# Layer with two routed gated feed-forward halves around chunked gated linear attention

A Trainium2 kernel in raw Bass, and a series of changes to it. Each change is traced through the code, then its result is given.

The kernel takes 2048 tokens in four blocks of 512 and puts each block through `ffn`, `attn` and a second `ffn`, with `x_res` holding the residual. In each feed-forward phase 22 chunks run: the tensor engine forms the gate in `GB`, the up projection in `UB` and a routing mask in `SB_`, the scalar and vector engines combine them into `t2`, and `down` accumulates into `YB`. Weights stream through two-slot buffers and are split into a high and a low float32r part, so that three matmuls stand for one float32 product. Attention works in sub-chunks of 64 tokens, with `state` carried from one to the next and `carry` passing it between the two blocks of a sequence. Every engine has its own instruction stream, and only counting semaphores such as `g_free`, `us_free`, `gu_prod` and `upd_ok` order one engine against another.

## The inputs

The reference program's inputs, by name, type and shape:

~~~text
L0_attn_x: float32 [2, 1024, 512]
L0_attn_Wq: float32 [512, 512]
L0_attn_Wk: float32 [512, 512]
L0_attn_Wv: float32 [512, 256]
L0_attn_Wgk1: float32 [512, 16]
L0_attn_Wgk2: float32 [16, 512]
L0_attn_bgk2: float32 [512]
L0_attn_Wg: float32 [512, 256]
L0_attn_Wnorm: float32 [64]
L0_attn_Wo: float32 [256, 512]
L0_ffn_gate_w: float32 [64, 512]
L0_ffn_mask_up_w: float32 [8, 512, 8]
L0_ffn_gate_proj_w: float32 [8, 352, 512]
L0_ffn_up_proj_w: float32 [8, 352, 512]
L0_ffn_down_proj_w: float32 [8, 512, 352]
L0_ffn_inv_map: int32 [8, 8]
~~~

## The kernel

This version passes the check below.

~~~python
from contextlib import ExitStack
import numpy as np
import concourse.bass as bass
from concourse import mybir
ALU = mybir.AluOpType
ACT = mybir.ActivationFunctionType
AX = mybir.AxisListType
F32 = mybir.dt.float32
F32R = mybir.dt.float32r
I32 = mybir.dt.int32
P = 128
TOK = 2048
SEQ = 1024
D = 512
KC = D // P
NB = 512
BLOCKS = TOK // NB
BPS = SEQ // NB
NT = NB // P
E = 64
G = 8
GS = E // G
I = 352
HALF = G * I // 2 // P
CH = 2 * HALF
GW = 2 * P * KC
TOPK = 8
H = 4
DV = 64
LOW = 16
CK = 64
NCK = NB // CK
EPS = 1e-5
SCALE = float(P) ** -0.5
NORM = 1.0 / 16.0
CREDIT = 2
AT_SLABS = H + 2
GU_BLOCK = 2 * CH + AT_SLABS
GU_AT = CH
GU_F2 = CH + AT_SLABS
R_STEPS = 22
A_STEPS = 68
def build(nc, x, wgu, wdn, wat, w_gate, w_mup, w_gk1, w_gk2, bgk, wnorm, wo, inv, c_id, c_mask, c_reset, c_iota, out):
    with ExitStack() as ctx:
        def sb(name, shape, dt=F32):
            return ctx.enter_context(nc.sbuf_tensor(name, shape, dt))
        def sem(name):
            return ctx.enter_context(nc.semaphore(name))
        raw_gu = sb("raw_gu", [P, 2, GW])
        raw_d = sb("raw_d", [P, 2, D])
        gu_hi = sb("gu_hi", [P, 2, GW], F32R)
        gu_lo = sb("gu_lo", [P, 2, GW], F32R)
        d_hi = sb("d_hi", [P, 2, D], F32R)
        d_lo = sb("d_lo", [P, 2, D], F32R)
        x_in = sb("x_in", [P, NT, D])
        x_res = sb("x_res", [P, NT, D])
        xn = sb("xn", [P, NT, D])
        x_hi = sb("x_hi", [P, KC, NB], F32R)
        x_lo = sb("x_lo", [P, KC, NB], F32R)
        m_all = sb("m_all", [P, 2, HALF, 2 * P])
        mask = sb("mask", [P, HALF, P])
        m_st = sb("m_st", [P, 2, 2 * P], F32R)
        mask_st = sb("mask_st", [P, 2, P], F32R)
        softT = sb("softT", [P, 2, NB], F32R)
        flatT = sb("flatT", [P, NB], F32R)
        a_hi = sb("a_hi", [P, 2, NB], F32R)
        a_lo = sb("a_lo", [P, 2, NB], F32R)
        tmp = sb("tmp", [P, 6, NB])
        wo_hi = sb("wo_hi", [P, 2, D], F32R)
        wo_lo = sb("wo_lo", [P, 2, D], F32R)
        gate_s = sb("gate_s", [P, KC, 2 * E], F32R)
        k1_hi = sb("k1_hi", [P, KC, LOW], F32R)
        k1_lo = sb("k1_lo", [P, KC, LOW], F32R)
        mup_hi = sb("mup_hi", [P, 2, KC, P], F32R)
        mup_lo = sb("mup_lo", [P, 2, KC, P], F32R)
        gk2_s = sb("gk2_s", [LOW, D])
        bias = sb("bias", [P, H])
        wn = sb("wn", [P, DV])
        ident = sb("ident", [P, P])
        reset = sb("reset", [P, NB])
        perm = sb("perm", [E, E])
        perm_i = sb("perm_i", [E, E], I32)
        perm_w = sb("perm_w", [E, E])
        iota = sb("iota", [E, 1])
        stats = sb("stats", [P, NT, 6])
        mv = sb("mv", [P, NT, 2])
        ve = sb("ve", [P, NT])
        rstd = sb("rstd", [P, NT])
        mhalf = sb("mhalf", [P, 16])
        r_m = sb("r_m", [P, NT * G])
        r_s = sb("r_s", [P, NT * G])
        top = sb("top", [P, NT, TOPK])
        qe = sb("qe", [P, H, NB])
        k2 = sb("k2", [P, H, NB])
        k2t = sb("k2t", [P, H, NT, P])
        scm = sb("scm", [P, H, NT, P])
        vt = sb("vt", [P, NT, H * DV])
        gt = sb("gt", [P, NT, H * DV])
        dec = sb("dec", [P, H, NCK])
        state = sb("state", [P, NCK, H, DV])
        carry = sb("carry", [P, 2, H * DV])
        ms = sb("ms", [P, 16])
        rr = sb("rr", [P, 16])
        sig, t1, t2 = tmp[:, 0, :], tmp[:, 1, :], tmp[:, 2, :]
        m_raw, m_top = tmp[:, 3, 0:2 * P], tmp[:, 3, 2 * P:4 * P]
        route = tmp[:, 0:3, :].rearrange("p a b -> p (a b)").rearrange("p (t c) -> p t c", t=NT)
        w_eT = tmp[0:E, 3, :]
        kd = xn
        r_a, r_b, r_c = (k2[:, i, 0:NT * E].rearrange("p (t e) -> p t e", t=NT) for i in range(3))
        z1s = k2t[0:LOW, 0, :, :].rearrange("p t c -> p (t c)")
        o_sb = k2[:, 0:2, :].rearrange("p a b -> p (a b)")
        o_w = k2[:, 2:4, :].rearrange("p a b -> p (a b)")
        o_g = tmp[:, 0:2, :].rearrange("p a b -> p (a b)")
        og_hi, og_lo = a_hi, a_lo
        lsp, mn, bc, df, eb, enb = (tmp[:, i, :] for i in range(6))
        bank = [ctx.enter_context(nc.psum_tensor(f"bank{i}", [P, NB], F32)) for i in range(8)]
        YB, GB, UB, SB_, XB = bank[0:4], bank[4], bank[5], bank[6], bank[7]
        ld_const = sem("ld_const")
        ld_mup = sem("ld_mup")
        ld_x = sem("ld_x")
        st_out = sem("st_out")
        gu_in = [sem(f"gu_in{i}") for i in range(2)]
        d_in = [sem(f"d_in{i}") for i in range(2)]
        gu_hi_ok, gu_lo_ok = sem("gu_hi_ok"), sem("gu_lo_ok")
        d_hi_ok, d_lo_ok = sem("d_hi_ok"), sem("d_lo_ok")
        gu_used, d_used = sem("gu_used"), sem("d_used")
        pool_init, carry_zero = sem("pool_init"), sem("carry_zero")
        setup_hi, setup_lo = sem("setup_hi"), sem("setup_lo")
        perm_ok = sem("perm_ok")
        stats_ok, mv_ok, rstd_ok, xn_ok = sem("stats_ok"), sem("mv_ok"), sem("rstd_ok"), sem("xn_ok")
        ve_ok = sem("ve_ok")
        xT_ok, x_hi_ok, x_lo_ok = sem("xT_ok"), sem("x_hi_ok"), sem("x_lo_ok")
        logit_ok, logit_cp, exp_ok, wT_ok, wT_cp, flat_ok, sexp_ok, routeT_ok, route_cp = (
            sem(n) for n in ("logit_ok", "logit_cp", "exp_ok", "wT_ok", "wT_cp", "flat_ok", "sexp_ok", "routeT_ok", "route_cp"))
        rstep = sem("rstep")
        m_mm, m_masked, m_top_ok, m_ok, staged = (sem(n) for n in ("m_mm", "m_masked", "m_top_ok", "m_ok", "staged"))
        g_ok, u_ok, g_free, gu_prod, us_free, a_hi_ok, a_lo_ok = (
            sem(n) for n in ("g_ok", "u_ok", "g_free", "gu_prod", "us_free", "a_hi_ok", "a_lo_ok"))
        x_ok = sem("x_ok")
        z1_ok, z1_cp, z_ok, q_ok, lsp_a, lsp_e, lsp_ok, eb_ok, enb_ok, ed_ok = (
            sem(n) for n in ("z1_ok", "z1_cp", "z_ok", "q_ok", "lsp_a", "lsp_e", "lsp_ok", "eb_ok", "enb_ok", "ed_ok"))
        astep = sem("astep")
        vg_ok, v_cp, k2T_ok, k2_cp, sc_ok, sc_cp, sc_mask, upd_ok, o_ok, o_cp, rms_v, rms_ok, sg_ok = (
            sem(n) for n in ("vg_ok", "v_cp", "k2T_ok", "k2_cp", "sc_ok", "sc_cp", "sc_mask", "upd_ok", "o_ok", "o_cp", "rms_v", "rms_ok", "sg_ok"))
        waited = sem("waited")
        ogT_ok, og_hi_ok, og_lo_ok, wo_ok = (sem(n) for n in ("ogT_ok", "og_hi_ok", "og_lo_ok", "wo_ok"))
        x_t = x.rearrange("(b t p) d -> b p t d", p=P, t=NT)
        out_t = out.rearrange("(b t p) d -> b p t d", p=P, t=NT)
        N_CONST = 10
        def wait(eng, s, v):
            if not (isinstance(v, int) and v <= 0):
                eng.wait_ge(s, v)
        def mup_copies(half):
            m = k2[:, 1, 0:KC * E].rearrange("p (k h e) -> p k h e", k=KC, h=2)[:, :, half, :]
            return m.unsqueeze(2).broadcast_to([P, KC, 4, E // 2])
        def update(h, c):
            col = (h % 2) * NB // 2 + (c // 2) * DV
            return ((GB, UB), (SB_, XB))[h // 2][c % 2][:, col:col + DV]
        def settled(eng):
            eng.sem_inc(waited, 1)
        def gu_at(t, off, i):
            return t * GU_BLOCK + off + i
        block = ctx.enter_context(nc.Block())
        @block.sync
        def _(sp):
            def slab(t, off, i, half, src):
                sp.wait_ge(gu_lo_ok, gu_at(t, off, i) + 1)
                sp.dma_start(raw_gu[:, half, :], src).then_inc(gu_in[half], 16)
            def dslab(n, half, src):
                sp.wait_ge(d_lo_ok, n + 1)
                sp.dma_start(raw_d[:, half, :], src).then_inc(d_in[half], 16)
            def ffn(t, ph):
                off = GU_F2 if ph else 0
                with sp.Fori(0, HALF) as j:
                    for half in range(2):
                        slab(t, off, j * 2 + half, half, wgu[half, j])
                        dslab((t * 2 + ph) * CH + j * 2 + half, half, wdn[half, j])
            def attn(t):
                for s in range(AT_SLABS):
                    slab(t, GU_AT, s, s % 2, wat[s])
            def blk(t, more):
                ffn(t, 0)
                attn(t)
                if more:
                    sp.wait_ge(x_ok, t * 3 + 1)
                    sp.dma_start(x_in[:], x_t[t + 1]).then_inc(ld_x, 16)
                ffn(t, 1)
            sp.dma_start(x_in[:], x_t[0]).then_inc(ld_x, 16)
            sp.dma_start(ident[:], c_id).then_inc(ld_const, 16)
            sp.dma_start(mask[:].rearrange("p a b -> p (a b)"), c_mask).then_inc(ld_const, 16)
            sp.dma_start(reset[:], c_reset).then_inc(ld_const, 16)
            sp.dma_start(iota[:], c_iota).then_inc(ld_const, 16)
            sp.dma_start(gk2_s[:], w_gk2).then_inc(ld_const, 16)
            sp.dma_start(bias[:], bgk).then_inc(ld_const, 16)
            sp.dma_start(wn[:], wnorm.partition_broadcast(P)).then_inc(ld_const, 16)
            sp.dma_start(perm_i[:], inv.partition_broadcast(E)).then_inc(ld_const, 16)
            sp.dma_start(k2[:, 0, :].rearrange("p (k e) -> p k e", k=KC)[:, :, 0:E], w_gate).then_inc(ld_const, 16)
            sp.dma_start(k2[:, 0, :].rearrange("p (k e) -> p k e", k=KC)[:, :, E:E + LOW], w_gk1).then_inc(ld_const, 16)
            sp.dma_start(k2[:, 1, 0:KC * E].rearrange("p (k e) -> p k e", k=KC), w_mup).then_inc(ld_mup, 16)
            sp.dma_start(k2[:, 2:4, :], wo).then_inc(ld_mup, 16)
            blk(0, True)
            with sp.Fori(1, BLOCKS - 1) as t:
                blk(t, True)
            blk(BLOCKS - 1, False)
        @block.gpsimd
        def _(pool):
            nc.gpsimd.memset(mhalf[:], -0.5).then_inc(pool_init, 1)
            nc.gpsimd.memset(carry[:], 0.0).then_inc(carry_zero, 1)
            nc.gpsimd.memset(scm[:], 0.0).then_inc(pool_init, 1)
            def rstd_of(r):
                pool.wait_ge(mv_ok, r + 1)
                settled(pool)
                nc.gpsimd.tensor_scalar(ve[:], mv[:, :, 1], EPS, None, ALU.add).then_inc(ve_ok, 1)
                pool.wait_ge(ve_ok, r + 1)
                nc.gpsimd.tensor_tensor(rstd[:], ve[:], mhalf[:, 0:NT], ALU.pow).then_inc(rstd_ok, 1)
            def ffn(t, ph, first):
                off = GU_F2 if ph else 0
                n0 = (t * 2 + ph) * CH
                rstd_of(t * 3 + 2 * ph)
                with pool.Fori(0, HALF) as j:
                    for half in range(2):
                        pool.wait_ge(gu_used, gu_at(t, off, j * 2 + half) + 1)
                        if first:
                            pool.wait_ge(m_ok, j * 2 + half + 1)
                        nc.gpsimd.tensor_copy(m_st[:, half, :], m_all[:, half, j, :])
                        nc.gpsimd.tensor_copy(mask_st[:, half, :], mask[:, j, :]).then_inc(staged, 1)
            def attn(t):
                rstd_of(t * 3 + 1)
                for h in range(H):
                    pool.wait_ge(sc_cp, t * H + h + 1)
                    settled(pool)
                    nc.gpsimd.affine_select(out=scm[:, h, :, :], in_=scm[:, h, :, :], compare_op=ALU.is_ge, fill=0.0,
                                            base=0, pattern=[[0, NT], [1, P]], channel_multiplier=-1).then_inc(sc_mask, 1)
                pool.wait_ge(rms_v, t * 2 + 2)
                nc.gpsimd.tensor_tensor(rr[:], ms[:], mhalf[:], ALU.pow).then_inc(rms_ok, 1)
            def blk(t, first):
                ffn(t, 0, first)
                attn(t)
                ffn(t, 1, False)
                pool.wait_ge(x_ok, t * 3 + 3)
                pool.dma_start(out_t[t], x_res[:]).then_inc(st_out, 16)
            pool.wait_ge(ld_const, 16 * N_CONST)
            blk(0, True)
            with pool.Fori(1, BLOCKS) as t:
                blk(t, False)
            pool.wait_ge(st_out, 16 * BLOCKS)
        @block.scalar
        def _(act):
            def copy(dst, src):
                return nc.scalar.activation(dst, src, ACT.Copy)
            def gu(t, off, j, half):
                act.wait_ge(gu_in[half], (t * (GU_BLOCK // 2) + off // 2 + j + 1) * 16)
                act.wait_ge(gu_used, gu_at(t, off, j * 2 + half) + 1)
                copy(gu_hi[:, half, :], raw_gu[:, half, :]).then_inc(gu_hi_ok, 1)
            def dn(t, ph, j, half):
                n = (t * 2 + ph) * CH + j * 2 + half
                act.wait_ge(d_in[half], ((t * 2 + ph) * HALF + j + 1) * 16)
                act.wait_ge(d_used, n + 1)
                copy(d_hi[:, half, :], raw_d[:, half, :]).then_inc(d_hi_ok, 1)
            def ln(r):
                for i in range(NT):
                    act.wait_ge(xT_ok, r * NT + i + 1)
                    copy(x_hi[:, :, i * P:(i + 1) * P], YB[i][:].rearrange("p (k c) -> p k c", k=KC)).then_inc(x_hi_ok, 1)
            def router(p):
                act.wait_ge(logit_ok, p + 1)
                copy(r_a[:], XB[:].rearrange("p (t c) -> p t c", t=NT)[:, :, 0:E]).then_inc(logit_cp, 1)
                act.wait_ge(rstep, p * R_STEPS + 3)
                nc.scalar.activation(r_b[:], r_b[:], ACT.Exp).then_inc(exp_ok, 1)
                act.wait_ge(wT_ok, p + 1)
                copy(w_eT, GB[0:E, :]).then_inc(wT_cp, 1)
                act.wait_ge(rstep, p * R_STEPS + 14)
                nc.scalar.activation(r_b[:], r_b[:], ACT.Exp).then_inc(sexp_ok, 1)
                for i in range(3):
                    act.wait_ge(routeT_ok, p * 3 + i + 1)
                    dst = softT[:, i, :] if i < 2 else flatT[:]
                    copy(dst, YB[i][:]).then_inc(route_cp, 1)
            def chunk(t, ph, j, half, last, first):
                off = GU_F2 if ph else 0
                n = (t * 2 + ph) * CH + j * 2 + half
                if half == 0:
                    gu(t, off, j, 1)
                elif not last:
                    gu(t, off, j + 1, 0)
                dn(t, ph, j, half)
                if first:
                    act.wait_ge(m_masked, n + 1)
                    copy(m_top.bitcast(F32R), m_raw).then_inc(m_top_ok, 1)
                act.wait_ge(g_ok, n + 1)
                act.wait_ge(gu_prod, n + 1)
                nc.scalar.activation(sig, GB[:], ACT.Silu).then_inc(g_free, 1)
                act.wait_ge(us_free, n + 1)
                act.wait_ge(d_used, n + 1)
                copy(a_hi[:, half, :], t2).then_inc(a_hi_ok, 1)
            def ffn(t, ph, first):
                ln(t * 3 + 2 * ph)
                router(t * 2 + ph)
                gu(t, GU_F2 if ph else 0, 0, 0)
                with act.Fori(0, HALF - 1) as j:
                    for half in range(2):
                        chunk(t, ph, j, half, False, first)
                for half in range(2):
                    chunk(t, ph, HALF - 1, half, True, first)
            def attn(t):
                ln(t * 3 + 1)
                act.wait_ge(z1_ok, t + 1)
                copy(z1s[:], XB[0:LOW, :]).then_inc(z1_cp, 1)
                for h in range(H):
                    gu(t, GU_AT, h // 2, h % 2)
                    act.wait_ge(astep, t * A_STEPS + 7 * h + 1)
                    nc.scalar.activation(lsp, YB[h % 2][:], ACT.Abs, bias=bias[:, h:h + 1]).then_inc(lsp_a, 1)
                    act.wait_ge(lsp_a, t * H + h + 1)
                    nc.scalar.activation(lsp, lsp, ACT.Exp, scale=-1.0).then_inc(lsp_e, 1)
                    act.wait_ge(lsp_e, t * H + h + 1)
                    nc.scalar.activation(lsp, lsp, ACT.Ln, bias=1.0).then_inc(lsp_ok, 1)
                    act.wait_ge(astep, t * A_STEPS + 7 * h + 3)
                    nc.scalar.activation(eb, bc, ACT.Exp, scale=NORM).then_inc(eb_ok, 1)
                    nc.scalar.activation(enb, bc, ACT.Exp, scale=-NORM).then_inc(enb_ok, 1)
                    act.wait_ge(astep, t * A_STEPS + 7 * h + 4)
                    nc.scalar.activation(df, df, ACT.Exp, scale=NORM).then_inc(ed_ok, 1)
                for s in range(2):
                    gu(t, GU_AT, H // 2, s)
                for i in range(NT):
                    if i < NT - 1:
                        act.wait_ge(vg_ok, t * (NT - 1) + i + 1)
                    else:
                        act.wait_ge(gu_used, gu_at(t, GU_AT, AT_SLABS) + CREDIT)
                    b = (SB_, XB)[i % 2]
                    copy(vt[:, i, :], b[:, 0:H * DV])
                    copy(gt[:, i, :], b[:, H * DV:]).then_inc(v_cp, 1)
                for h in range(H):
                    act.wait_ge(k2T_ok, t * H + h + 1)
                    copy(k2t[:, h, :, :], YB[h % 2][:].rearrange("p (t c) -> p t c", t=NT)).then_inc(k2_cp, 1)
                    act.wait_ge(sc_ok, t * H + h + 1)
                    if h == 0:
                        act.wait_ge(pool_init, 2)
                    b = YB[2 + h % 2][:].rearrange("p (t c) -> p t c", t=NT)
                    copy(scm[0:CK, h, :, 0:CK], b[0:CK, :, 0:CK])
                    copy(scm[CK:P, h, :, CK:P], b[CK:P, :, CK:P]).then_inc(sc_cp, 1)
                nc.scalar.activation(o_g, gt[:].rearrange("p t c -> p (t c)"), ACT.Exp, scale=-1.0).then_inc(sg_ok, 1)
                for i in range(2):
                    act.wait_ge(o_ok, t * 2 + i + 1)
                    copy(o_sb[:, i * NB:(i + 1) * NB], (SB_, XB)[i][:]).then_inc(o_cp, 1)
                for i in range(2):
                    act.wait_ge(ogT_ok, t * 2 + i + 1)
                    copy(og_hi[:, i, :], YB[i][:]).then_inc(og_hi_ok, 1)
            def blk(t, first):
                ffn(t, 0, first)
                attn(t)
                ffn(t, 1, False)
            act.wait_ge(ld_const, 16 * N_CONST)
            raw = k2[:, 0, :].rearrange("p (k e) -> p k e", k=KC)
            copy(gate_s[:, :, 0:E], raw[:, :, 0:E])
            copy(k1_hi[:], raw[:, :, E:E + LOW])
            act.wait_ge(ld_mup, 32)
            for half in range(2):
                copy(mup_hi[:, half, :, :].rearrange("p k (r e) -> p k r e", r=4), mup_copies(half))
            copy(wo_hi[:], k2[:, 2:4, :]).then_inc(setup_hi, 1)
            blk(0, True)
            with act.Fori(1, BLOCKS) as t:
                blk(t, False)
        @block.vector
        def _(dve):
            def tt(dst, a, b, op):
                return nc.vector.tensor_tensor(dst, a, b, op)
            def gu(t, off, j, half):
                dve.wait_ge(gu_hi_ok, gu_at(t, off, j * 2 + half) + 1)
                tt(gu_lo[:, half, :], raw_gu[:, half, :], gu_hi[:, half, :].bitcast(F32), ALU.subtract).then_inc(gu_lo_ok, 1)
            def dn(t, ph, j, half):
                dve.wait_ge(d_hi_ok, (t * 2 + ph) * CH + j * 2 + half + 1)
                tt(d_lo[:, half, :], raw_d[:, half, :], d_hi[:, half, :].bitcast(F32), ALU.subtract).then_inc(d_lo_ok, 1)
            def ln(r, src, t):
                if src is x_in:
                    dve.wait_ge(ld_x, (t + 1) * 16)
                for i in range(NT):
                    last = nc.vector.bn_stats(stats[:, i, :], src[:, i, :])
                last.then_inc(stats_ok, 1)
                dve.wait_ge(stats_ok, r + 1)
                settled(dve)
                for i in range(NT):
                    last = nc.vector.bn_aggr(mv[:, i, :], stats[:, i, :])
                last.then_inc(mv_ok, 1)
                dve.wait_ge(mv_ok, r + 1)
                dve.wait_ge(rstd_ok, r + 1)
                for i in range(NT):
                    nc.vector.tensor_scalar(xn[:, i, :], src[:, i, :], mv[:, i, 0:1], rstd[:, i:i + 1],
                                            ALU.subtract, ALU.mult).then_inc(xn_ok, 1)
                for i in range(NT):
                    dve.wait_ge(x_hi_ok, r * NT + i + 1)
                    tt(x_lo[:, :, i * P:(i + 1) * P], YB[i][:].rearrange("p (k c) -> p k c", k=KC),
                       x_hi[:, :, i * P:(i + 1) * P].bitcast(F32), ALU.subtract).then_inc(x_lo_ok, 1)
            def chain(s, base):
                n = [0]
                def step(ins, alone=False):
                    n[0] += 1
                    ins.then_inc(s, 1)
                    dve.wait_ge(s, base + n[0])
                    if alone:
                        settled(dve)
                return step, n
            def bcast(ap, n):
                return ap.unsqueeze(len(ap.shape)).broadcast_to(list(ap.shape) + [n])
            def router(p):
                step, n = chain(rstep, p * R_STEPS)
                r_g = [v[:].rearrange("p t (g s) -> p (t g) s", g=G) for v in (r_a, r_b, r_c)]
                mx, sm = r_m[:, 0:NT], r_s[:, 0:NT]
                dve.wait_ge(logit_cp, p + 1)
                step(tt(r_a[:], XB[:].rearrange("p (t c) -> p t c", t=NT)[:, :, E:2 * E], r_a[:], ALU.add))
                step(nc.vector.tensor_reduce(mx, r_a[:], AX.X, ALU.max))
                step(tt(r_b[:], r_a[:], bcast(mx, E), ALU.subtract))
                dve.wait_ge(exp_ok, p + 1)
                step(nc.vector.tensor_reduce(sm, r_b[:], AX.X, ALU.add))
                step(nc.vector.reciprocal(sm, sm))
                step(tt(r_a[:], r_b[:], bcast(sm, E), ALU.mult), True)
                for i in range(NT):
                    last = nc.vector.max(top[:, i, :], r_a[:, i, :])
                step(last, True)
                for i in range(NT):
                    last = nc.vector.match_replace(r_b[:, i, :], top[:, i, :], r_a[:, i, :], 0.0)
                step(last)
                step(tt(r_c[:], r_a[:], r_b[:], ALU.subtract))
                dve.wait_ge(flat_ok, p + 1)
                step(nc.vector.tensor_copy(r_c[:], UB[:, 0:NT * E].rearrange("p (t e) -> p t e", t=NT)))
                step(nc.vector.tensor_scalar(r_a[:], r_c[:], 0.0, -1e9, ALU.is_equal, ALU.mult))
                step(tt(r_a[:], r_a[:], r_c[:], ALU.add))
                step(nc.vector.tensor_reduce(r_m[:], r_g[0], AX.X, ALU.max))
                step(tt(r_g[1], r_g[0], bcast(r_m[:], GS), ALU.subtract))
                dve.wait_ge(sexp_ok, p + 1)
                step(nc.vector.tensor_reduce(r_s[:], r_g[1], AX.X, ALU.add))
                step(nc.vector.reciprocal(r_s[:], r_s[:]))
                step(tt(r_g[0], r_g[1], bcast(r_s[:], GS), ALU.mult))
                HE = E // 2
                soft = r_a[:].rearrange("p t (h e) -> p t h e", h=2)
                flat = r_c[:].rearrange("p t (h e) -> p t h e", h=2)
                rs = route[:, :, 0:2 * P].rearrange("p t (h c) -> p t h c", h=2)
                rf = route[:, :, 2 * P:3 * P].rearrange("p t (h c) -> p t h c", h=2)
                step(nc.vector.tensor_copy(rs[:, :, :, 0:HE].bitcast(F32R), soft))
                step(tt(rs[:, :, :, HE:2 * HE], soft, rs[:, :, :, 0:HE], ALU.subtract))
                step(nc.vector.tensor_copy(rs[:, :, :, 2 * HE:4 * HE], rs[:, :, :, 0:2 * HE]))
                step(nc.vector.tensor_copy(rf[:, :, :, 0:HE].bitcast(F32R), flat))
                step(tt(rf[:, :, :, HE:2 * HE], flat, rf[:, :, :, 0:HE], ALU.subtract))
                assert n[0] == R_STEPS, n
            def chunk(t, ph, j, half, last, first):
                off = GU_F2 if ph else 0
                n = (t * 2 + ph) * CH + j * 2 + half
                if half == 0:
                    gu(t, off, j, 1)
                elif not last:
                    gu(t, off, j + 1, 0)
                dn(t, ph, j, half)
                if first:
                    dve.wait_ge(m_mm, n + 1)
                    mb = mask[:, j, :].unsqueeze(1).broadcast_to([P, 2, P])
                    tt(m_raw.rearrange("p (a c) -> p a c", a=2), XB[:, 0:2 * P].rearrange("p (a c) -> p a c", a=2),
                       mb, ALU.mult).then_inc(m_masked, 1)
                    dve.wait_ge(m_top_ok, n + 1)
                    nc.vector.tensor_copy(m_all[0:E, half, j, :], m_top[0:E, :])
                    tt(m_all[E:P, half, j, :], m_raw[E:P, :], m_top[E:P, :], ALU.subtract).then_inc(m_ok, 1)
                dve.wait_ge(g_free, n + 1)
                dve.wait_ge(u_ok, n + 1)
                tt(t1, UB[:], sig, ALU.mult).then_inc(gu_prod, 1)
                dve.wait_ge(gu_prod, n + 2)
                dve.wait_ge(gu_used, gu_at(t, off, j * 2 + half) + 1 + CREDIT)
                tt(t2, SB_[:], t1, ALU.mult).then_inc(us_free, 1)
                dve.wait_ge(us_free, n + 1)
                dve.wait_ge(a_hi_ok, n + 1)
                tt(a_lo[:, half, :], t2, a_hi[:, half, :].bitcast(F32), ALU.subtract).then_inc(a_lo_ok, 1)
            def ffn(t, ph, first):
                src = x_res if ph else x_in
                ln(t * 3 + 2 * ph, src, t)
                router(t * 2 + ph)
                gu(t, GU_F2 if ph else 0, 0, 0)
                with dve.Fori(0, HALF - 1) as j:
                    for half in range(2):
                        chunk(t, ph, j, half, False, first)
                for half in range(2):
                    chunk(t, ph, HALF - 1, half, True, first)
                dve.wait_ge(d_used, (t * 2 + ph + 1) * CH + CREDIT)
                if not ph:
                    wait(dve, st_out, t * 16)
                for i in range(NT):
                    last = nc.vector.scalar_tensor_tensor(x_res[:, i, :], YB[i][:], 0.5, src[:, i, :], ALU.mult, ALU.add)
                last.then_inc(x_ok, 1)
                dve.wait_ge(x_ok, t * 3 + 2 * ph + 1)
            def attn(t):
                ln(t * 3 + 1, x_res, t)
                step, n = chain(astep, t * A_STEPS)
                for h in range(H):
                    gu(t, GU_AT, h // 2, h % 2)
                    dve.wait_ge(z_ok, t * H + h + 1)
                    step(nc.vector.tensor_scalar(mn, YB[h % 2][:], bias[:, h:h + 1], 0.0, ALU.add, ALU.min))
                    dve.wait_ge(lsp_ok, t * H + h + 1)
                    step(tt(mn, mn, lsp, ALU.subtract))
                    step(nc.vector.tensor_tensor_scan(bc, reset[:], mn, 0.0, ALU.mult, ALU.add))
                    b3 = bc.rearrange("p (c s) -> p c s", s=CK)
                    step(tt(df.rearrange("p (c s) -> p c s", s=CK), b3[:, :, CK - 1:CK].broadcast_to([P, NCK, CK]), b3, ALU.subtract))
                    dve.wait_ge(q_ok, t * H + h + 1)
                    dve.wait_ge(eb_ok, t * H + h + 1)
                    nc.vector.scalar_tensor_tensor(qe[:, h, :], YB[2 + h % 2][:], SCALE, eb, ALU.mult, ALU.mult)
                    step(nc.vector.tensor_copy(dec[:, h, :], eb.rearrange("p (c s) -> p c s", s=CK)[:, :, CK - 1]))
                    dve.wait_ge(gu_used, gu_at(t, GU_AT, h) + 1 + CREDIT)
                    dve.wait_ge(enb_ok, t * H + h + 1)
                    kb = (GB, UB)[h % 2]
                    step(tt(kd[:, h, :], kb[:], enb, ALU.mult))
                    dve.wait_ge(ed_ok, t * H + h + 1)
                    step(tt(k2[:, h, :], kb[:], df, ALU.mult))
                for s in range(2):
                    gu(t, GU_AT, H // 2, s)
                if isinstance(t, int):
                    slot = carry[:, t % BPS, :]
                    dve.wait_ge(carry_zero, 1)
                else:
                    slot = carry[:, t % BPS, :]
                step(nc.vector.tensor_copy(state[:, 0, :, :].rearrange("p h v -> p (h v)"), slot))
                for h in range(H):
                    dve.wait_ge(upd_ok, t * H + h // 2 * 2 + 2)
                    for c in range(NCK):
                        new = state[:, c + 1, h, :] if c + 1 < NCK else carry[:, 1, h * DV:(h + 1) * DV]
                        step(nc.vector.scalar_tensor_tensor(new, state[:, c, h, :], dec[:, h, c:c + 1],
                                                            update(h, c), ALU.mult, ALU.add))
                o3, w3 = (v.rearrange("p (a v) -> p a v", v=DV) for v in (o_sb, o_w))
                g1 = gt[:].rearrange("p t c -> p (t c)")
                dve.wait_ge(sg_ok, t + 1)
                step(nc.vector.tensor_scalar(o_g, o_g, 1.0, None, ALU.add))
                step(nc.vector.reciprocal(o_g, o_g))
                step(tt(o_g, o_g, g1, ALU.mult))
                step(tt(o_g.rearrange("p (a v) -> p a v", v=DV), o_g.rearrange("p (a v) -> p a v", v=DV),
                        wn[:].unsqueeze(1).broadcast_to([P, 16, DV]), ALU.mult))
                dve.wait_ge(o_cp, t * 2 + 2)
                step(tt(o_w, o_sb, o_sb, ALU.mult))
                nc.vector.tensor_reduce(ms[:], w3, AX.X, ALU.add).then_inc(rms_v, 1)
                dve.wait_ge(rms_v, t * 2 + 1)
                nc.vector.tensor_scalar(ms[:], ms[:], 1.0 / DV, EPS, ALU.mult, ALU.add).then_inc(rms_v, 1)
                dve.wait_ge(rms_ok, t + 1)
                step(tt(w3, o3, bcast(rr[:], DV), ALU.mult))
                step(tt(o_w, o_w, o_g, ALU.mult))
                for i in range(2):
                    dve.wait_ge(og_hi_ok, t * 2 + i + 1)
                    tt(og_lo[:, i, :], YB[i][:], og_hi[:, i, :].bitcast(F32), ALU.subtract).then_inc(og_lo_ok, 1)
                for i in range(NT):
                    dve.wait_ge(wo_ok, t * NT + i + 1)
                    last = tt(x_res[:, i, :], (YB[2], YB[3], GB, UB)[i][:], x_res[:, i, :], ALU.add)
                last.then_inc(x_ok, 1)
                dve.wait_ge(x_ok, t * 3 + 2)
                assert n[0] == A_STEPS, n
            def blk(t, first):
                ffn(t, 0, first)
                attn(t)
                ffn(t, 1, False)
            dve.sem_inc(gu_lo_ok, CREDIT)
            dve.sem_inc(d_lo_ok, CREDIT)
            dve.sem_inc(gu_prod, 1)
            dve.wait_ge(ld_const, 16 * N_CONST)
            nc.vector.tensor_copy(perm_w[:], perm_i[:]).then_inc(perm_ok, 1)
            dve.wait_ge(perm_ok, 1)
            nc.vector.tensor_scalar(perm[:], perm_w[:], 0.0, float(E), ALU.is_lt, ALU.mult).then_inc(perm_ok, 1)
            dve.wait_ge(perm_ok, 2)
            tt(perm[:], perm[:], perm_w[:], ALU.add).then_inc(perm_ok, 1)
            dve.wait_ge(perm_ok, 3)
            nc.vector.tensor_scalar(perm[:], perm[:], iota[:, 0:1], None, ALU.is_equal).then_inc(perm_ok, 1)
            dve.wait_ge(setup_hi, 1)
            raw = k2[:, 0, :].rearrange("p (k e) -> p k e", k=KC)
            tt(gate_s[:, :, E:2 * E], raw[:, :, 0:E], gate_s[:, :, 0:E].bitcast(F32), ALU.subtract)
            tt(k1_lo[:], raw[:, :, E:E + LOW], k1_hi[:].bitcast(F32), ALU.subtract)
            for half in range(2):
                tt(mup_lo[:, half, :, :].rearrange("p k (r e) -> p k r e", r=4), mup_copies(half),
                   mup_hi[:, half, :, :].bitcast(F32).rearrange("p k (r e) -> p k r e", r=4), ALU.subtract)
            tt(wo_lo[:], k2[:, 2:4, :], wo_hi[:].bitcast(F32), ALU.subtract).then_inc(setup_lo, 1)
            blk(0, True)
            with dve.Fori(1, BLOCKS) as t:
                blk(t, False)
        @block.tensor
        def _(pe):
            mm = nc.tensor.matmul
            def three(dst, w, xs, start, stop):
                (wh, wl), (xh, xl) = w, xs
                mm(dst, wh, xh, start=start, stop=False)
                mm(dst, wl, xh, start=False, stop=False)
                return mm(dst, wh, xl, start=False, stop=stop)
            def ln(r):
                for i in range(NT):
                    pe.wait_ge(xn_ok, r * NT + i + 1)
                    for k in range(KC):
                        last = nc.tensor.transpose(YB[i][:, k * P:(k + 1) * P], xn[:, i, k * P:(k + 1) * P], ident[:])
                    last.then_inc(xT_ok, 1)
            def router(r, p):
                for i in range(NT):
                    pe.wait_ge(x_lo_ok, r * NT + i + 1)
                    for k in range(KC):
                        for part in (x_hi, x_lo):
                            last = mm(XB[:, i * P:(i + 1) * P], part[:, k, i * P:(i + 1) * P], gate_s[:, k, :],
                                      start=(k == 0 and part is x_hi), stop=(k == KC - 1 and part is x_lo))
                last.then_inc(logit_ok, 1)
                pe.wait_ge(rstep, p * R_STEPS + 9)
                settled(pe)
                for i in range(NT):
                    last = nc.tensor.transpose(GB[0:E, i * P:(i + 1) * P], r_c[:, i, :], ident[:])
                last.then_inc(wT_ok, 1)
                pe.wait_ge(wT_cp, p + 1)
                for i in range(NT):
                    last = mm(UB[:, i * E:(i + 1) * E], w_eT[:, i * P:(i + 1) * P], perm[:], start=True, stop=True)
                last.then_inc(flat_ok, 1)
                pe.wait_ge(rstep, p * R_STEPS + R_STEPS)
                for s in range(3):
                    for i in range(NT):
                        last = nc.tensor.transpose(YB[s][:, i * P:(i + 1) * P], route[:, i, s * P:(s + 1) * P], ident[:])
                    last.then_inc(routeT_ok, 1)
            def xk(k):
                return x_hi[:, k, :], x_lo[:, k, :]
            def gu(t, ph, j, half, first):
                off = GU_F2 if ph else 0
                n = (t * 2 + ph) * CH + j * 2 + half
                pe.wait_ge(gu_lo_ok, gu_at(t, off, j * 2 + half) + 1 + CREDIT)
                hi, lo = (v[:, half, :].rearrange("p (k c) -> p k c", k=KC) for v in (gu_hi, gu_lo))
                if first:
                    wait(pe, m_masked, n)
                    for k in range(KC):
                        mm(XB[:, 0:2 * P], mup_hi[:, half, k, :], hi[:, k, :], start=(k == 0), stop=False)
                        mm(XB[:, 0:2 * P], mup_lo[:, half, k, :], hi[:, k, :], start=False, stop=False)
                        mm(XB[:, 0:2 * P], mup_hi[:, half, k, :], lo[:, k, :], start=False, stop=False)
                        last = mm(XB[:, 0:2 * P], mup_lo[:, half, k, :], lo[:, k, :], start=False, stop=(k == KC - 1))
                    last.then_inc(m_mm, 1)
                def main(b, c):
                    for k in range(KC):
                        three(b[:], (hi[:, k, c:c + P], lo[:, k, c:c + P]), xk(k), k == 0, False)
                def soft(b, c):
                    return mm(b[:], m_st[:, half, c:c + P], softT[:, half, :], start=False, stop=True)
                wait(pe, g_free, n)
                main(GB, 0)
                if not first:
                    pe.wait_ge(staged, n + 1)
                    soft(GB, 0).then_inc(g_ok, 1)
                wait(pe, us_free, n)
                main(UB, P)
                if first:
                    pe.wait_ge(staged, n + 1)
                    soft(GB, 0).then_inc(g_ok, 1)
                soft(UB, P).then_inc(u_ok, 1)
                r0 = half * E
                mm(SB_[:], mask_st[r0:r0 + E, half, :], flatT[r0:r0 + E, :], start=True, stop=True).then_inc(gu_used, 1)
            def down(t, ph, j, half, start, stop):
                n = (t * 2 + ph) * CH + j * 2 + half
                pe.wait_ge(d_lo_ok, n + 1 + CREDIT)
                pe.wait_ge(a_lo_ok, n + 1)
                for i in range(NT):
                    c = slice(i * P, (i + 1) * P)
                    last = three(YB[i][:], (a_hi[:, half, c], a_lo[:, half, c]), (d_hi[:, half, :], d_lo[:, half, :]), start, stop)
                return last.then_inc(d_used, 1)
            def ffn(t, ph, first):
                r, p = t * 3 + 2 * ph, t * 2 + ph
                ln(r)
                router(r, p)
                gu(t, ph, 0, 0, first)
                for i in range(3):
                    pe.wait_ge(route_cp, p * 3 + i + 1)
                def pair(j, start):
                    gu(t, ph, j, 1, first)
                    down(t, ph, j, 0, start, False)
                    gu(t, ph, j + 1, 0, first)
                    down(t, ph, j, 1, False, False)
                pair(0, True)
                with pe.Fori(1, HALF - 1) as j:
                    pair(j, False)
                gu(t, ph, HALF - 1, 1, first)
                down(t, ph, HALF - 1, 0, False, False)
                down(t, ph, HALF - 1, 1, False, True)
            def attn(t):
                s0 = t * A_STEPS
                r = t * 3 + 1
                ln(r)
                pe.wait_ge(x_lo_ok, (r + 1) * NT)
                for k in range(KC):
                    last = three(XB[0:LOW, :], (k1_hi[:, k, :], k1_lo[:, k, :]), xk(k), k == 0, k == KC - 1)
                last.then_inc(z1_ok, 1)
                for h in range(H):
                    pe.wait_ge(gu_lo_ok, gu_at(t, GU_AT, h) + 1 + CREDIT)
                    hi, lo = (v[:, h % 2, :].rearrange("p (k c) -> p k c", k=KC) for v in (gu_hi, gu_lo))
                    if h >= 2:
                        pe.wait_ge(astep, s0 + 7 * (h - 1))
                    if h == 0:
                        pe.wait_ge(z1_cp, t + 1)
                    mm(YB[h % 2][:], gk2_s[:, h * P:(h + 1) * P], z1s[:], start=True, stop=True).then_inc(z_ok, 1)
                    for b, c, done in ((YB[2 + h % 2], 0, q_ok), ((GB, UB)[h % 2], P, gu_used)):
                        for k in range(KC):
                            last = three(b[:], (hi[:, k, c:c + P], lo[:, k, c:c + P]), xk(k), k == 0, k == KC - 1)
                        last.then_inc(done, 1)
                pe.wait_ge(gu_lo_ok, gu_at(t, GU_AT, AT_SLABS) + CREDIT)
                hi, lo = (v[:].rearrange("p s (k c) -> p (s k) c", k=2) for v in (gu_hi, gu_lo))
                for i in range(NT):
                    c = slice(i * P, (i + 1) * P)
                    if i >= 2:
                        pe.wait_ge(v_cp, t * NT + i - 1)
                    for k in range(KC):
                        last = three((SB_, XB)[i % 2][:], (x_hi[:, k, c], x_lo[:, k, c]), (hi[:, k, :], lo[:, k, :]),
                                     k == 0, k == KC - 1)
                        if i == NT - 1 and k == 1:
                            last.then_inc(gu_used, 1)
                    last.then_inc(gu_used if i == NT - 1 else vg_ok, 1)
                for h in range(H):
                    if h == 0:
                        pe.wait_ge(astep, s0 + 7 * H)
                    if h >= 2:
                        pe.wait_ge(k2_cp, t * H + h - 1)
                    for i in range(NT):
                        c = slice(i * P, (i + 1) * P)
                        last = nc.tensor.transpose(YB[h % 2][:, c], k2[:, h, c], ident[:])
                    last.then_inc(k2T_ok, 1)
                    if h >= 2:
                        pe.wait_ge(sc_cp, t * H + h - 1)
                    for i in range(NT):
                        c = slice(i * P, (i + 1) * P)
                        last = mm(YB[2 + h % 2][:, c], kd[:, h, c], qe[:, h, c], start=True, stop=True)
                    last.then_inc(sc_ok, 1)
                pe.wait_ge(v_cp, (t + 1) * NT)
                for h in range(H):
                    pe.wait_ge(k2_cp, t * H + h + 1)
                    for c in range(NCK):
                        rows = slice(c % 2 * CK, (c % 2 + 1) * CK)
                        last = mm(update(h, c), k2t[rows, h, c // 2, :],
                                  vt[rows, c // 2, h * DV:(h + 1) * DV], start=True, stop=True)
                    last.then_inc(upd_ok, 1)
                pe.wait_ge(sc_mask, (t + 1) * H)
                pe.wait_ge(astep, s0 + 7 * H + 1 + NCK * H)
                for i in range(NT):
                    b = (SB_, XB)[i // 2]
                    for h in range(H):
                        col = slice((i % 2) * H * DV + h * DV, (i % 2) * H * DV + (h + 1) * DV)
                        mm(b[:, col], scm[:, h, i, :], vt[:, i, h * DV:(h + 1) * DV], start=True, stop=False,
                           skip_group_check=True)
                        for half in range(2):
                            q0 = i * P + half * CK
                            last = mm(b[half * CK:(half + 1) * CK, col], qe[:, h, q0:q0 + CK], state[:, 2 * i + half, h, :],
                                      start=False, stop=True, skip_group_check=True)
                    if i % 2:
                        last.then_inc(o_ok, 1)
                pe.wait_ge(astep, s0 + A_STEPS)
                for v in range(2):
                    for i in range(NT):
                        c = i * H * DV + v * P
                        last = nc.tensor.transpose(YB[v][:, i * P:(i + 1) * P], o_w[:, c:c + P], ident[:])
                    last.then_inc(ogT_ok, 1)
                pe.wait_ge(og_lo_ok, t * 2 + 2)
                for i in range(NT):
                    c = slice(i * P, (i + 1) * P)
                    for v in range(2):
                        last = three((YB[2], YB[3], GB, UB)[i][:], (og_hi[:, v, c], og_lo[:, v, c]), (wo_hi[:, v, :], wo_lo[:, v, :]),
                                     v == 0, v == 1)
                    last.then_inc(wo_ok, 1)
            def blk(t, first):
                ffn(t, 0, first)
                attn(t)
                ffn(t, 1, False)
            pe.sem_inc(gu_used, CREDIT)
            pe.sem_inc(d_used, CREDIT)
            pe.wait_ge(ld_const, 16 * N_CONST)
            pe.wait_ge(setup_lo, 1)
            pe.wait_ge(perm_ok, 4)
            blk(0, True)
            with pe.Fori(1, BLOCKS) as t:
                blk(t, False)
def kernel(**inputs):
    import concourse.bacc as bacc
    from concourse.bass_utils import run_bass_kernel_spmd as run
    f = {k.replace("L0_", ""): np.ascontiguousarray(v) for k, v in inputs.items()}
    def fold(w):
        return w.reshape(-1, P, w.shape[1]).transpose(1, 0, 2)
    def inner(w):
        return w.reshape(2, HALF, P, KC, P).transpose(0, 1, 4, 3, 2)
    wgu = np.concatenate([inner(f["ffn_gate_proj_w"]), inner(f["ffn_up_proj_w"])], axis=-1).reshape(2, HALF, P, GW)
    wdn = f["ffn_down_proj_w"].transpose(0, 2, 1).reshape(2, HALF, P, D)
    heads = [np.concatenate([fold(f[n][:, h * P:(h + 1) * P]) for n in ("attn_Wq", "attn_Wk")], axis=-1) for h in range(H)]
    vg = fold(np.concatenate([f["attn_Wv"], f["attn_Wg"]], axis=1))
    wat = np.stack([w.reshape(P, GW) for w in heads] + [vg[:, 2 * s:2 * s + 2, :].reshape(P, GW) for s in range(2)])
    inv = f["ffn_inv_map"]
    inv = inv.view(np.int32).reshape(G, GS, -1)[:, :, 0].reshape(E)
    row = np.arange(P)
    col = np.arange(HALF * P)
    arrays = {
        "x": f["attn_x"].reshape(TOK, D),
        "wgu": wgu,
        "wdn": wdn,
        "wat": wat,
        "w_gate": fold(f["ffn_gate_w"].T),
        "w_mup": fold(f["ffn_mask_up_w"].transpose(1, 0, 2).reshape(D, E)),
        "w_gk1": fold(f["attn_Wgk1"]),
        "w_gk2": f["attn_Wgk2"],
        "bgk": f["attn_bgk2"].reshape(H, P).T,
        "wnorm": f["attn_Wnorm"],
        "wo": fold(f["attn_Wo"]),
        "inv": inv,
        "c_id": np.eye(P, dtype=np.float32),
        "c_mask": (col[None, :] // I == (row[:, None] % (E // 2)) // GS).astype(np.float32),
        "c_reset": np.broadcast_to((np.arange(NB) % CK != 0).astype(np.float32), (P, NB)),
        "c_iota": np.arange(E, dtype=np.float32)[:, None],
    }
    nc = bacc.Bacc("TRN2", target_bir_lowering=False, num_devices=1)
    arrays = {k: np.ascontiguousarray(v) for k, v in arrays.items()}
    args = [nc.dram_tensor(k, v.shape, mybir.dt.from_np(v.dtype), kind="ExternalInput").ap() for k, v in arrays.items()]
    out = nc.dram_tensor("out", (TOK, D), F32, kind="ExternalOutput").ap()
    build(nc, *args, out)
    res = run(nc, [arrays], core_ids=[0])
    return res.results[0]["out"].reshape(f["attn_x"].shape)
~~~

## The check

Each version is built for the chip and then run in the instruction-level simulator with its race detector on. The run must end, and the outputs must be finite and agree with the reference within bounds. A version can fail by a data race (a PSUM bank conflict among them), a semaphore race, a deadlock, NaN or inf, wrong values, a read of memory that it has not written, or a refusal by the build. The simulator fills memory that was never written with NaN and refuses most reads of bytes that still belong to an earlier tile.

## Change 1, to the kernel above

This one passes the check and is taken as given; a later change starts from it.

~~~diff
--- before.py
+++ after.py
@@ -134,8 +134,8 @@
             sem(n) for n in ("logit_ok", "logit_cp", "exp_ok", "wT_ok", "wT_cp", "flat_ok", "sexp_ok", "routeT_ok", "route_cp"))
         rstep = sem("rstep")
         m_mm, m_masked, m_top_ok, m_ok, staged = (sem(n) for n in ("m_mm", "m_masked", "m_top_ok", "m_ok", "staged"))
-        g_ok, u_ok, g_free, gu_prod, us_free, a_hi_ok, a_lo_ok = (
-            sem(n) for n in ("g_ok", "u_ok", "g_free", "gu_prod", "us_free", "a_hi_ok", "a_lo_ok"))
+        g_ok, u_ok, sig_e, sig_1, sig_r, g_free, gu_prod, us_free, a_hi_ok, a_lo_ok = (
+            sem(n) for n in ("g_ok", "u_ok", "sig_e", "sig_1", "sig_r", "g_free", "gu_prod", "us_free", "a_hi_ok", "a_lo_ok"))
         x_ok = sem("x_ok")
         z1_ok, z1_cp, z_ok, q_ok, lsp_a, lsp_e, lsp_ok, eb_ok, enb_ok, ed_ok = (
             sem(n) for n in ("z1_ok", "z1_cp", "z_ok", "q_ok", "lsp_a", "lsp_e", "lsp_ok", "eb_ok", "enb_ok", "ed_ok"))
~~~

## Change 2, on top of change 1

~~~diff
--- before.py
+++ after.py
@@ -286,8 +286,7 @@
                     act.wait_ge(m_masked, n + 1)
                     copy(m_top.bitcast(F32R), m_raw).then_inc(m_top_ok, 1)
                 act.wait_ge(g_ok, n + 1)
-                act.wait_ge(gu_prod, n + 1)
-                nc.scalar.activation(sig, GB[:], ACT.Silu).then_inc(g_free, 1)
+                nc.scalar.activation(sig, GB[:], ACT.Exp, scale=-1.0).then_inc(sig_e, 1)
                 act.wait_ge(us_free, n + 1)
                 act.wait_ge(d_used, n + 1)
                 copy(a_hi[:, half, :], t2).then_inc(a_hi_ok, 1)
@@ -455,10 +454,16 @@
                     dve.wait_ge(m_top_ok, n + 1)
                     nc.vector.tensor_copy(m_all[0:E, half, j, :], m_top[0:E, :])
                     tt(m_all[E:P, half, j, :], m_raw[E:P, :], m_top[E:P, :], ALU.subtract).then_inc(m_ok, 1)
+                dve.wait_ge(sig_e, n + 1)
+                nc.vector.tensor_scalar(sig, sig, 1.0, None, ALU.add).then_inc(sig_1, 1)
+                dve.wait_ge(sig_1, n + 1)
+                nc.vector.reciprocal(sig, sig).then_inc(sig_r, 1)
+                dve.wait_ge(sig_r, n + 1)
+                tt(t1, GB[:], sig, ALU.mult).then_inc(g_free, 1)
                 dve.wait_ge(g_free, n + 1)
                 dve.wait_ge(u_ok, n + 1)
-                tt(t1, UB[:], sig, ALU.mult).then_inc(gu_prod, 1)
-                dve.wait_ge(gu_prod, n + 2)
+                tt(t1, UB[:], t1, ALU.mult).then_inc(gu_prod, 1)
+                dve.wait_ge(gu_prod, n + 1)
                 dve.wait_ge(gu_used, gu_at(t, off, j * 2 + half) + 1 + CREDIT)
                 tt(t2, SB_[:], t1, ALU.mult).then_inc(us_free, 1)
                 dve.wait_ge(us_free, n + 1)
@@ -548,7 +553,6 @@
                 ffn(t, 1, False)
             dve.sem_inc(gu_lo_ok, CREDIT)
             dve.sem_inc(d_lo_ok, CREDIT)
-            dve.sem_inc(gu_prod, 1)
             dve.wait_ge(ld_const, 16 * N_CONST)
             nc.vector.tensor_copy(perm_w[:], perm_i[:]).then_inc(perm_ok, 1)
             dve.wait_ge(perm_ok, 1)
~~~

The change replaces the scalar engine's `Silu` with an `Exp`, an add, a `reciprocal` and a multiply by `GB` on the vector engine, and moves `g_free` and `gu_prod` accordingly. Two things are to be checked: whether the next chunk's `Exp` writes `sig` only after `tt(t1, GB[:], sig, ALU.mult)` has read it, and whether `gu_prod` at `n + 1` means that this chunk's product in `t1` is complete.

On the scalar engine chunk `n` writes `sig` with the `Exp` and then stands at `act.wait_ge(us_free, n + 1)`. The vector engine raises `us_free` only with `tt(t2, SB_[:], t1, ALU.mult)`, issued behind `dve.wait_ge(g_free, n + 1)`, and `g_free` is raised when `tt(t1, GB[:], sig, ALU.mult)` completes. The next `Exp` comes after that wait, so `sig` has been read. The tensor engine's `wait(pe, g_free, n)` guards `GB` likewise; behind `sig_e`, that count covers the `Exp`'s read too.

With `dve.sem_inc(gu_prod, 1)` removed, `tt(t1, UB[:], t1, ALU.mult)` makes the only increment, one per chunk. `HALF` is 11, so a phase has 22 chunks, numbered without gaps. Before chunk `n`'s product the count is `n`, and `n + 1` therefore requires that product's completion. The in-place steps on `sig` are separated by `sig_1` and `sig_r`, and the re-read of `t1` by `g_free`. No circle closes: `sig_e` rests on `g_ok`, which asks for `gu_lo_ok`, for `g_free` at `n` and, in the first phase, for `us_free` at `n` and `m_ok`, all raised before the `sig_e` wait.

Verdict: it passes the check.

Result: the version passed the check.

## Change 3, on top of change 2

~~~diff
--- before.py
+++ after.py
@@ -553,6 +553,7 @@
                 ffn(t, 1, False)
             dve.sem_inc(gu_lo_ok, CREDIT)
             dve.sem_inc(d_lo_ok, CREDIT)
+            dve.sem_inc(gu_prod, 1)
             dve.wait_ge(ld_const, 16 * N_CONST)
             nc.vector.tensor_copy(perm_w[:], perm_i[:]).then_inc(perm_ok, 1)
             dve.wait_ge(perm_ok, 1)
~~~

The change makes the vector engine increment `gu_prod` once at start-up, while the wait in `chunk` stays at `n + 1`. Two things are to be checked: whether `dve.wait_ge(gu_prod, n + 1)` passes only after `tt(t1, UB[:], t1, ALU.mult)` of the same chunk has completed, and whether `us_free` reaches the tensor engine only after that instruction has finished reading `UB`.

`gu_prod` now has two sources: the start-up `dve.sem_inc(gu_prod, 1)` and one increment per chunk from `tt(t1, UB[:], t1, ALU.mult)`. Before chunk `n`'s product completes the count is already 1 + `n`, exactly what `dve.wait_ge(gu_prod, n + 1)` asks. In chunk 0 the count is 1 and the wait for 1 passes at once. The following wait, on `gu_used`, counts tensor-engine matmuls and says nothing about `t1`. So `tt(t2, SB_[:], t1, ALU.mult)` reads `t1` with no wait covering the product that writes it. The Trainium skill's page on VectorE states that the pipeline flush does not make such a same-engine read-after-write safe, so a chip can take stale elements too: here the gate product still without its `UB` factor.

`us_free` rides on the completion of `tt(t2, SB_[:], t1, ALU.mult)`, which stands behind the `UB` product in a strict FIFO queue, and in `gu` the tensor engine rewrites `UB` only after `wait(pe, us_free, n)`. The unordered read of `t1` comes before `us_free` is raised, in the very first chunk.

Verdict: it fails with a data race.

Result: the version failed with a data race.

~~~text
RaceCondition: Single-core race (core 0)
READ(tmp) without proper synchronization with prior op WRITE(tmp) which is DVE instruction #63, but this READ is only synchronized with DVE instructions through #62.
Prior Instruction I-1680 : DVE TensorTensor wait:S[u_ok]>=R[DVE_tmp_1645] out=[dt.float32@tmp_set+512:[[3072, 128], [1, 512]]] in=[dt.float32@bank5_set:[[512, 128], [1, 512]], dt.float32@tmp_set+512:[[3072, 128], [1, 512]]] op=AluOpType.mult  update:S[gu_prod]++1
Current Instruction I-1685 : DVE TensorTensor wait:S[gu_used]>=R[DVE_tmp_1682] out=[dt.float32@tmp_set+1024:[[3072, 128], [1, 512]]] in=[dt.float32@bank6_set:[[512, 128], [1, 512]], dt.float32@tmp_set+512:[[3072, 128], [1, 512]]] op=AluOpType.mult  update:S[us_free]++1
~~~

## Change 4, on top of change 2

~~~diff
--- before.py
+++ after.py
@@ -160,6 +160,7 @@
             eng.sem_inc(waited, 1)
         def gu_at(t, off, i):
             return t * GU_BLOCK + off + i
+        print('left', nc.sbuf_bytes_remaining)
         block = ctx.enter_context(nc.Block())
         @block.sync
         def _(sp):
@@ -286,6 +287,7 @@
                     act.wait_ge(m_masked, n + 1)
                     copy(m_top.bitcast(F32R), m_raw).then_inc(m_top_ok, 1)
                 act.wait_ge(g_ok, n + 1)
+                wait(act, g_free, n)
                 nc.scalar.activation(sig, GB[:], ACT.Exp, scale=-1.0).then_inc(sig_e, 1)
                 act.wait_ge(us_free, n + 1)
                 act.wait_ge(d_used, n + 1)
@@ -517,7 +519,7 @@
                     slot = carry[:, t % BPS, :]
                 step(nc.vector.tensor_copy(state[:, 0, :, :].rearrange("p h v -> p (h v)"), slot))
                 for h in range(H):
-                    dve.wait_ge(upd_ok, t * H + h // 2 * 2 + 2)
+                    dve.wait_ge(upd_ok, t * H + h + 1)
                     for c in range(NCK):
                         new = state[:, c + 1, h, :] if c + 1 < NCK else carry[:, 1, h * DV:(h + 1) * DV]
                         step(nc.vector.scalar_tensor_tensor(new, state[:, c, h, :], dec[:, h, c:c + 1],
~~~

The change adds a build-time print and a scalar-engine wait on `g_free`, and makes the vector engine wait in `attn` for `upd_ok` per head instead of per head pair. Two things are to be checked: whether the vector engine's reads of `update(h, c)` stay clear of the tensor engine's writes for the next head in the same banks, and whether `g_free` can always reach `n` before the `Exp`.

`update(h, c)` takes its bank from `((GB, UB), (SB_, XB))[h // 2][c % 2]` and its column from `(h % 2) * NB // 2 + (c // 2) * DV`. Heads 0 and 1 therefore share `GB` and `UB`: head 0 in columns 0 to 255, head 1 in 256 to 511, both on all 128 partitions. The tensor engine raises `upd_ok` after a head's eight matmuls and enters head 1 behind `k2_cp` alone, which the scalar engine supplies. At `t` = 0 and `h` = 0 the vector engine passes on `upd_ok` 1 and reads `update(0, 0)` in `GB`, while head 1's even chunks write `GB` from column 256 to 511. No wait orders the two. The Trainium skill's PSUM page says disjoint columns of one bank and quadrant still collide, so a chip is harmed too. Heads 2 and 3 repeat the fault in `SB_` and `XB`, later in the loop.

Before chunk `n`'s `wait(act, g_free, n)`, the scalar engine has already waited for `us_free` at `n`, which the vector engine raises after `g_free` reaches `n`. That wait never blocks; the collision in `attn` remains.

Verdict: it fails with a data race.

Result: the version failed with a data race.

~~~text
PsumBankConflict: PSUM bank conflict (core 0): DVE READ(bank4) and the earlier PE WRITE(bank4) both use PSUM bank 4, partitions 0-31, and nothing orders them: the earlier instruction is PE instruction #1501 and engine DVE is only synchronized with PE instructions through #1494. Two engines may not access one 2048-byte PSUM bank within the same 32-partition quadrant at the same time, reads included and whether or not their bytes overlap (here partitions 0-127 on PE and 0-127 on DVE): the bank is one single-ported RAM per partition and the hardware does not arbitrate. On trn2 the NEFF runs to completion and NRT reports TRAINIUM_NC_ERROR_TYPE_PSUM_COLLISION (NRT_EXEC_COMPLETED_WITH_ERR, code 1004), a colliding read can return corrupted data and a colliding Activation or DVE write is mostly dropped; measured for every pairing of a PE write, an Activation read or write and a DVE read or write in one block, clean across quadrants and across banks. Order the two with a semaphore wait, or put them on different banks. (neuron-cc's scheduler fences such pairs, in a pass concourse does not run; Tile serializes the accesses to each PSUM bank.)
[cut]
~~~
